# A change to a kernel

A Trainium2 kernel in raw Bass. Each change is traced through the code before it is run; then its result is given, and at the end why.

## The reference

~~~python
import numpy as np
import jax
import jax.numpy as jnp
def _softmax(x, axis=-1):
    return jax.nn.softmax(x, axis=axis)
def _gelu(x):
    return jax.nn.gelu(x, approximate=True)
def _silu(x):
    return jax.nn.silu(x)
def _sigmoid(x):
    return jax.nn.sigmoid(x)
def _layernorm(x, axis=-1, eps=1e-05):
    m = jnp.mean(x, axis=axis, keepdims=True)
    v = jnp.var(x, axis=axis, keepdims=True)
    return (x - m) / jnp.sqrt(v + eps)
def _scatter_add(tgt, idx, src, axis=0):
    return tgt.at[idx].add(src)
def _segment_sum(src, seg, n):
    return jax.ops.segment_sum(src, seg, n)
kernel_name = 'mk_adj_resnorm_d1_adj_r2_c253b2'
def setup_inputs(seed: int=0):
    np.random.seed(seed)
    _w = jnp.asarray
    def _rec_inputs():
        import jax
        import jax.numpy as jnp
        _gk = jax.random.key(seed)
        x = -0.0005207 + 1.001 * jax.random.normal(jax.random.fold_in(_gk, 1), (8192, 128), jnp.float32)
        _w = (1.0 + jnp.arange(8192, dtype=jnp.float32)) ** (-0.5)
        _w = _w / _w.mean()
        _pij = jnp.clip(0.00195312 * _w[:, None] * _w[None, :], 0.0, 1.0)
        _a = jax.random.uniform(jax.random.fold_in(_gk, 2), (8192, 8192)) < _pij
        adj = _a.astype(jnp.int32)
        return (x, adj)
    x, adj = _rec_inputs()
    def _L0_gnn_setup():
        import jax, jax.numpy as jnp
        import numpy as np
        ALPHA = 0.2
        MASK_VAL = -9000000000000000.0
        key = jax.random.key(seed)
        k1, k2, k3, k4 = jax.random.split(key, 4)
        N, Fin, Fout = (4096, 128, 128)
        h = jax.random.normal(k1, (N, Fin), dtype=jnp.float32)
        adj = jax.random.randint(k2, (N, N), 0, 2, dtype=jnp.int32)
        W = jax.random.normal(k3, (Fin, Fout), dtype=jnp.float32) * 0.06
        a = jax.random.normal(k4, (2 * Fout, 1), dtype=jnp.float32) * 0.06
        return {'h': h, 'adj': adj, 'W': W, 'a': a}
    _L0_gnn_all = _L0_gnn_setup()
    _L0_gnn_in = {k: v for k, v in _L0_gnn_all.items() if k in ('W', 'a')}
    del _L0_gnn_all
    return {'x': x, 'adj': adj, 'L0_gnn_W': _L0_gnn_in['W'], 'L0_gnn_a': _L0_gnn_in['a']}
def reference(x, adj, L0_gnn_W, L0_gnn_a):
    import jax
    import jax.numpy as jnp
    def _L0_gnn_ref(h, adj, W, a):
        import jax, jax.numpy as jnp
        import numpy as np
        ALPHA = 0.2
        MASK_VAL = -9000000000000000.0
        Fout = W.shape[1]
        Wh = h @ W
        a1, a2 = (a[:Fout, 0], a[Fout:, 0])
        e = (Wh @ a1)[:, None] + (Wh @ a2)[None, :]
        e = jnp.where(e > 0, e, ALPHA * e)
        e = jnp.where(adj > 0, e, MASK_VAL)
        attention = jax.nn.softmax(e, axis=1)
        h_prime = attention @ Wh
        return jax.nn.elu(h_prime)
    x = _layernorm(x + _L0_gnn_ref(x, adj, L0_gnn_W, L0_gnn_a), axis=-1)
    return x
_drawn_inputs = setup_inputs
def setup_inputs(seed=0):
    import zlib
    import numpy as np
    out = dict(_drawn_inputs(seed))
    spreads = {}
    factors = {}
    for name, (base, spread) in spreads.items():
        noise = np.random.default_rng([zlib.crc32(name.encode()), seed]).standard_normal(out[name].shape)
        drawn = base * np.exp(spread * noise) if base else spread * noise
        out[name] = jnp.asarray(drawn.astype(out[name].dtype))
    for name, factor in factors.items():
        out[name] = (out[name] * factor).astype(out[name].dtype)
    return out
~~~

## The kernel

This version passes the check below. Parts that the changes do not touch are left out, as marked.

~~~python
from contextlib import ExitStack
import concourse.bass as bass
from concourse import mybir
ALU = mybir.AluOpType
ACT = mybir.ActivationFunctionType
F32 = mybir.dt.float32
F16 = mybir.dt.float16
I32 = mybir.dt.int32
U8 = mybir.dt.uint8
F8 = mybir.dt.float8e4
AX = mybir.AxisListType
P = 128
LEAK = 0.2
LN_EPS = 1e-5
TINY = 1e-30
V_TOP = 16384.0
MASKED = -9e15
NARROW = 8.0
def gat_kernel(nc, x, adj, W, a, out):
    N, D = x.shape
    assert D == P and N % 512 == 0
    RB = 4
    GROUP = RB * P
    NG = N // GROUP
    NC = N // P
    UC = 2
    SC = 4
    SLABS = NC // SC
    RING = 4
    MB = 4
    KB = 2
    KL = 6
    TB = 2
    LATE_PAIRS = 10
    PAIR_LEAD = 4
    FIRST_SPLIT = 2
    SPLIT_BLOCKS = RB
    WARM = 10
    EARLY = 1
    DB = 4
    SIDE_BITS = ((0x01010101, 0x02020202), (0x04040404, 0x08080808))
    ODD_SCALE = 0.25
    STEEP = 1e30
    IB = 4
    PB = 4
    AHEAD = 2
    TAIL = PB
    PACK_LEAD = 5
    NORM_LEAD = 7
    FIRST_DMA = 16
    FIRST_LONG = 10
    PACK_RAMP, NORM_RAMP = SLABS + 4, SLABS + 5
    C1 = D + 1
    CW = D + 2
    X_FIRST = 10
    SP_LOADS = 20
    VQ = NC // SC
    SLAB = SC * GROUP
    with ExitStack() as ctx:
        def sb(name, shape, dt):
            return ctx.enter_context(nc.sbuf_tensor(name, shape, dt))
        def ps(name, shape, dt):
            return ctx.enter_context(nc.psum_tensor(name, shape, dt))
        def sem(name):
            return ctx.enter_context(nc.semaphore(name))
        slabs = sb("slabs", [P, RING * SLAB], I32)
        slab = [slabs[:, k * SLAB:(k + 1) * SLAB].rearrange("p (q h m) -> p q h m", q=2, h=2) for k in range(RING)]
        mask_bytes = [sb(f"mask{k}", [P, SLAB], U8) for k in range(MB)]
        mask = [m[:, :].rearrange("p (q m h) -> p q h m", q=2, h=2) for m in mask_bytes]
        mask_ints = [m[:, :].bitcast(I32).rearrange("p (q w) -> p q w", q=2) for m in mask_bytes]
        W8 = SLAB // 8
        packed = [sb(f"packed{k}", [P, W8], I32)[:, :] for k in range(KB)]
        values = sb("values", [P, NC * 4 * C1], F16)
        V = values[:, :].rearrange("p (c k w) -> p c k w", k=4, w=C1)
        s_row = sb("s_row", [P, N], F32)
        neg_t = sb("neg_t", [P, NC], F32)
# ... lines 77 to 86 left out
        assert 2 * PB * W4 <= NC * CW
        assert N <= RING * SLAB and 2 * N <= NC * 2 * C1
        adj_row = slabs[:, 0:N]
        cap = adj_row.bitcast(F32)
# ... lines 91 to 96 left out
        rest_part = rest_words[:, :].rearrange("p (r w) -> p r w", w=C1)
        assert SC == RB and 2 * SC * C1 >= 2 * GROUP
        def prods(m):
            room = (v_words[:, (m + 2) * QW:(m + 3) * QW] if m + 2 < VQ else
                    x_turned[:, :] if m + 2 == VQ else rest_words[:, :]
                    ).rearrange("p (k c w) -> p k c w", c=SC, w=C1)
            return [room[:, k] for k in range(room.shape[1])]
        spare = sb("spare", [P, 1], F32)
        neg_max = sb("neg_max", [P, 1], F32)
# ... lines 106 to 110 left out
        WIDE_Q = range(1, VQ)
        QW = SC * 2 * C1
        s_lines = sb("s_lines", [NC, P], F32)
        s_line = nc.dram_tensor("s_line", (NC, P), F32)
# ... lines 115 to 126 left out
        T_MAX, WH_MAX, T_MIN_NEG, T_NEG, T_NEG_LEAK, WH_INV, TO_TOP, TO_MEAN, RANGE, NARROW_F, TO_TOP_ODD = (
# ... lines 128 to 137 left out
        def pos_words(g, k):
            return (words if g else first_words)[:, k * W4:(k + 1) * W4]
        def neg_words(g, k):
            return pos_words(g, PB + k)
        def sides(words_of):
            return words_of.rearrange("p (c q w) -> p q c w", c=SC, q=2)
        neg_part, mix = (scratch[:, k * RB * C1:(k + 1) * RB * C1].rearrange("p (r w) -> p r w", w=C1)
                         for k in range(2))
# ... lines 146 to 155 left out
        veps = sb("veps", [P, RB], F32)
        rstd = sb("rstd", [P, RB], F32)
        psT = [ps(f"psT{k}", [P, GROUP], F32) for k in range(4)]
        turned = [psT[k][:, 0:GROUP // 2].bitcast(F16).rearrange("p (c m) -> p c m", c=SC) for k in range(TB)]
        turned_words = [psT[k][:, 0:GROUP // 2].bitcast(I32).rearrange("p (c w) -> p c w", c=SC) for k in range(TB)]
        swung = [m.bitcast(F16).rearrange("p (c w) -> p c w", c=SC) for m in swung_words]
        def by_dma(e):
            return e >= FIRST_DMA
        def pe_turns(e):
            return e + 1
        def dma_turns(e):
            k = e - FIRST_DMA
            return k % DB, k // DB + 1
        def turned_mask(n):
            e = n // 2
            if by_dma(e):
                return swung_words[dma_turns(e)[0]].rearrange("p (c w) -> p c w", c=SC)
            return turned_words[(pe_turns(e) - 1) % TB]
        def wait_turned(eng, e):
            if by_dma(e):
                slot, uses = dma_turns(e)
                eng.wait_ge(swung_landed[slot], 16 * uses)
            else:
                eng.wait_ge(psT_ready, pe_turns(e))
        def pack_slot(e):
            return e % KB if e < FIRST_LONG else KB + (e - FIRST_LONG) % KL
        def pack_slot_used_by(e):
            if e < FIRST_LONG:
                return e - KB
            return e - KL if e >= FIRST_LONG + KL else -1
        def turned_last(e):
            return max(d for d in range(e) if not by_dma(d) and pe_turns(d) == pe_turns(e) - TB)
        def pairs_ahead_of(p):
            return [e for e in range(1, NG * SLABS // 2)
                    if not by_dma(e) and (2 * e - 1 if e <= LATE_PAIRS else max(2 * LATE_PAIRS, 2 * e - PAIR_LEAD)) == p]
        def split_block(g, r):
            return g >= FIRST_SPLIT and r < SPLIT_BLOCKS
        def up_to(n, lead, ramp):
            return min(NG * SLABS, n + 1 + min(lead, AHEAD + max(0, n - ramp)))
        acc = [ps(f"acc{r}", [P, 512], F32) for r in range(RB)]
        neg_acc = [psT[r][:, :] for r in range(SPLIT_BLOCKS)]
        p_xt = [psT[2 * k][:, :] for k in range(2)]
        p_srow = psT[1][:, :]
        p_lines = acc[0][0:NC, 0:P]
        p_stat = acc[1][0:3, 0:P]
        p_tops = acc[2][:, 0:3]
        p_mean = psT[3][:, 0:D]
        p_wh = [[acc[2 * k][:, 0:2 * CW], acc[2 * k + 1][:, 0:2 * CW]] for k in range(2)]
        w_in_landed = sem("w_in_landed")
        a_in_landed = sem("a_in_landed")
        x_landed = [sem(f"x_landed{k}") for k in range(NG)]
        slab_landed = [sem(f"slab_landed{k}") for k in range(RING)]
        x_res_landed = sem("x_res_landed")
        swung_landed = [sem(f"swung_landed{k}") for k in range(DB)]
        out_stored = sem("out_stored")
        consts_ready = sem("consts_ready")
        wt_ready = sem("wt_ready")
        wt_copied = sem("wt_copied")
        mean_taken = sem("mean_taken")
        xt_ready = sem("xt_ready")
        xt_copied = sem("xt_copied")
        wh_ready = sem("wh_ready")
        wh_dve = sem("wh_dve")
        wh_act = sem("wh_act")
        lines_turned = sem("lines_turned")
        lines_ready = sem("lines_ready")
        lines_stored = sem("lines_stored")
        srow_landed = sem("srow_landed")
        srow_ready = sem("srow_ready")
        srow_copied = sem("srow_copied")
        gmax_ready = sem("gmax_ready")
        dve_step = sem("dve_step")
        pmax_in = sem("pmax_in")
        tops_turned = sem("tops_turned")
        tops_found = sem("tops_found")
        pmax_out = sem("pmax_out")
# ... lines 232 to 282 left out
        def path_of(eng):
            eng.wait_ge(narrow_ready, 1)
            return eng.value_load(narrow[0:1, 0:1], min_val=0, max_val=1)
        def load_slab(eng, n):
            g, m, k = n // SLABS, n % SLABS, n % RING
            for q in range(2):
                eng.dma_start(slab[k][:, q, :, :], adj_pairs[:, 2 * g + q, :, m * SC * P:(m + 1) * SC * P]
                              ).then_inc(slab_landed[k], 16)
        block = ctx.enter_context(nc.Block())
        @block.sync
        def _(sp):
# ... lines 294 to 304 left out
            with sp.If(path_of(sp) == 1):
# ... lines 306 to 309 left out
                sp.wait_ge(wt_ready, 3)
                for e in range(FIRST_DMA, NG * SLABS // 2):
                    if by_dma(e):
                        slot, uses = dma_turns(e)
# ... lines 314 to 317 left out
            with sp.Else():
                for k in range(RING):
                    sp.wait_ge(slab_landed[k], 32)
                sp.wait_ge(mask_ready, AHEAD)
                sp.dma_start(adj_row, adj_rows[:, 0, :]).then_inc(row_landed, 16)
                with sp.Fori(1, NC) as i:
# ... lines 324 to 333 left out
        def _(pool):
# ... lines 335 to 337 left out
            nc.gpsimd.affine_select(out=ident[:, :], in_=ident[:, :], compare_op=ALU.not_equal, fill=1.0,
                                    base=0, pattern=[[-1, P]], channel_multiplier=1).then_inc(consts_ready, 1)
            pool.wait_ge(consts_ready, 1)
            nc.gpsimd.tensor_copy(ident_h[:, :], ident[:, :]).then_inc(consts_ready, 1)
# ... lines 342 to 344 left out
            def products_of(m):
                cs = slice(m * SC, (m + 1) * SC)
                for prod, q in zip(prods(m), (q1, q2)):
                    nc.gpsimd.tensor_tensor(prod, wh[:, cs, 0:C1],
                                            q[:, cs].unsqueeze(2).broadcast_to([P, SC, C1]), ALU.mult
                                            ).then_inc(prod_ready, 1)
# ... lines 351 to 356 left out
            def rows(m):
                return m.unsqueeze(2).broadcast_to([P, RB, D])
            def number(k, shape):
                ap = numbers[:, k:k + 1]
                return ap.unsqueeze(2).broadcast_to(shape) if len(shape) == 3 else ap.broadcast_to(shape)
            tt = nc.gpsimd.tensor_tensor
            full, few = [P, RB, D], [P, RB]
            STEPS = 7
            def epilogue(g):
                base = 2 + g * STEPS
                n = [0]
                def chain(ins):
                    ins.then_inc(pool_step, 1)
                    n[0] += 1
                    pool.wait_ge(pool_step, base + n[0])
                pool.wait_ge(inverse_ready, 2 * g + 2)
                chain(tt(fill[:, :, :], mean_wh[:, :].unsqueeze(1).broadcast_to(full), rows(empty[:, :]), ALU.mult))
# ... lines 374 to 399 left out
                    tt(rstd[:, one], veps[:, one], numbers[:, 2:3], ALU.pow).then_inc(rstd_ready, 1)
            with pool.Else():
                pool.wait_ge(mv_ready, NG)
                tt(veps[:, :], mv[:, :, 1], number(1, few), ALU.add).then_inc(pool_step, 1)
                pool.wait_ge(pool_step, done + 1)
                tt(rstd[:, :], veps[:, :], number(2, few), ALU.pow).then_inc(rstd_ready, 1)
        @block.scalar
        def _(act):
            act.dma_start(w_in[:, 0:D], W).then_inc(w_in_landed, 16)
            act.dma_start(a_in[:, :], a.rearrange("(k p) o -> p (k o)", p=P),
                          allow_slow_non_contiguous=True).then_inc(a_in_landed, 16)
            def turn_x(g):
                act.wait_ge(xt_ready, g + 1)
                if g >= 2:
                    act.wait_ge(wh_ready, g - 1)
                nc.scalar.copy(x_t[g % 2][:, :], p_xt[g % 2]).then_inc(xt_copied, 1)
            def half_sign(n, q):
                if q == 0:
                    act.wait_ge(slab_landed[n], 32)
                ins = nc.scalar.activation(mask[n][:, q], slab[n][:, q], ACT.Sign)
                if q == 1:
                    ins.then_inc(mask_ready, 1)
            def keep_wh(g):
                act.wait_ge(wh_ready, g + 1)
                half = p_wh[g % 2][1].rearrange("p (c w) -> p c w", w=CW)
                nc.scalar.copy(wh[:, g * RB + 2:(g + 1) * RB, :], half).then_inc(wh_act, 1)
            turn_x(0)
            turn_x(1)
            keep_wh(0)
            for g in range(2, NG):
                turn_x(g)
                if g == 3:
                    act.wait_ge(srow_ready, 1)
                    nc.scalar.copy(s_row[:, 0:GROUP], p_srow).then_inc(srow_copied, 1)
                keep_wh(g - 1)
                if g == 9:
                    half_sign(0, 0)
                if g == 12:
                    half_sign(0, 1)
            keep_wh(NG - 1)
            act.wait_ge(lines_turned, 1)
            nc.scalar.copy(s_lines[:, :], p_lines).then_inc(lines_ready, 1)
            def normalize(n):
                act.wait_ge(slab_landed[n % RING], 32 * (n // RING + 1))
                if n >= MB:
                    act.wait_ge(pack_ready, n - MB + 1)
                nc.scalar.activation(mask[n % MB], slab[n % RING], ACT.Sign).then_inc(mask_ready, 1)
            def load_next(n):
                if SP_LOADS <= n < NG * SLABS - RING:
                    act.wait_ge(mask_ready, n + 1)
                    load_slab(act, n + RING)
            normalize(1)
            act.wait_ge(bias_ready, 2)
            nc.scalar.activation(q1[:, :], neg_t[:, :], ACT.Exp, bias=stat[:, T_NEG], scale=-1.0).then_inc(q_ready, 1)
            nc.scalar.activation(q2[:, :], neg_t[:, :], ACT.Exp, bias=stat[:, T_NEG_LEAK], scale=-LEAK).then_inc(q_ready, 1)
            def factors():
                act.wait_ge(z_ready, 2)
                nc.scalar.activation(alpha[:, :], zmin[:, :], ACT.Exp).then_inc(q_ready, 1)
                nc.scalar.activation(beta[:, :], zmax[:, :], ACT.Exp, scale=-1.0).then_inc(q_ready, 1)
            def high_values(m):
                if m == 0:
                    act.wait_ge(qs_ready, 4)
                if m - 2 in WIDE_Q:
                    act.wait_ge(low_parts, m - 1)
                for k, q in enumerate((q1, q2)):
                    if m in WIDE_Q and k < len(prods(m)):
                        act.wait_ge(prod_ready, 2 * (m - WIDE_Q[0]) + k + 1)
                        ins = nc.scalar.copy(V[:, m * SC:(m + 1) * SC, 2 * k, :], prods(m)[k])
                    else:
                        for c in range(m * SC, (m + 1) * SC):
                            ins = nc.scalar.activation(V[:, c, 2 * k, :], wh[:, c, 0:C1], ACT.Copy, scale=q[:, c:c + 1])
                    ins.then_inc(high_act, 1)
            act.wait_ge(xt_ready, NG)
            high_values(0)
            def compare(g, m, n):
                if n >= IB:
                    act.wait_ge(pos_ready, 2 * (n - IB + 1))
                for c in range(SC // 2, SC):
                    ins = nc.scalar.activation(above[m % IB][:, c * GROUP:(c + 1) * GROUP],
                                               s_row[:, g * GROUP:(g + 1) * GROUP], ACT.Relu,
                                               bias=steep_t[:, m * SC + c:m * SC + c + 1], scale=STEEP)
                ins.then_inc(above_act, 1)
            act.wait_ge(srow_copied, 1)
            act.wait_ge(steep_ready, 1)
            def evacuate(g):
                if type(g) is not int or g > 0:
                    act.wait_ge(total_ready, g)
                for r in range(RB):
                    if r < RB - 1:
                        act.wait_ge(sums_done, (RB - 1) * g + r + 1)
                    else:
                        act.wait_ge(slab_used, SLABS * g + SLABS)
                    i = g * RB + r
                    below = neg_acc[r][:, C1:2 * C1] if split_block(g, r) else acc[r][:, 2 * C1:3 * C1]
                    nc.scalar.activation(neg_part[:, r, :], below, ACT.Copy, scale=beta[:, i:i + 1]).then_inc(part_ready, 1)
                    nc.scalar.activation(rest_part[:, r, :], acc[r][:, C1:2 * C1], ACT.Copy,
                                         scale=alpha[:, i:i + 1]).then_inc(part_ready, 1)
            def elu(g):
                act.wait_ge(h_ready, g + 1)
                nc.scalar.activation(hpos[:, :, :], h[:, :, :], ACT.Relu).then_inc(elu_parts, 1)
                nc.scalar.activation(hneg[:, :, :], h[:, :, :], ACT.Relu, scale=-1.0).then_inc(elu_parts, 1)
                act.wait_ge(elu_parts, 3 * g + 2)
                nc.scalar.activation(hneg[:, :, :], hneg[:, :, :], ACT.Exp, scale=-1.0).then_inc(elu_parts, 1)
            def store(g):
                act.wait_ge(y_ready, g + 1)
                act.dma_start(out_rows[:, bass.ds(g * RB, RB), :], y_out[:, :, :]).then_inc(out_stored, 16)
            def load_res(g):
                if type(g) is not int or g > 0:
                    act.wait_ge(res_ready, g)
                act.dma_start(x_res[:, :, :], x_rows[:, bass.ds(g * RB, RB), :]).then_inc(x_res_landed, 16)
            def group(g, first):
                if g == 1:
                    act.wait_ge(srow_landed, 16)
                for m in range(SLABS):
                    if first and m:
                        high_values(m)
                    if first and m == 3:
                        factors()
                    if m == 9 and not first:
                        elu(g - 1)
                    if m == 1 and g > 1:
                        store(g - 2)
                    if m == 3 and not first:
                        evacuate(g - 1)
                        load_res(g - 1)
                    compare(g, m, g * SLABS + m)
                    n = g * SLABS + m
                    for i in range(up_to(n - 1, NORM_LEAD, NORM_RAMP), up_to(n, NORM_LEAD, NORM_RAMP)):
                        normalize(i)
                        load_next(i - 1)
            def general_rows(i):
                act.wait_ge(scores_ready, i + 1)
                nc.scalar.activation(score, score, ACT.Exp, bias=neg_max[:, 0:1]).then_inc(probs_ready, 1)
            def general_group(g):
                load_res(g)
                for r in range(RB):
                    general_rows(g * RB + r)
                elu(g)
                store(g)
            def lower_sums(r):
                act.wait_ge(sums_done, (RB - 1) * (NG - 1) + r + 1)
                i = (NG - 1) * RB + r
                below = neg_acc[r][:, C1:2 * C1] if split_block(NG - 1, r) else acc[r][:, 2 * C1:3 * C1]
                nc.scalar.activation(neg_part[:, r, :], below, ACT.Copy, scale=beta[:, i:i + 1]).then_inc(part_ready, 1)
                nc.scalar.activation(rest_part[:, r, :], acc[r][:, C1:2 * C1], ACT.Copy,
                                     scale=alpha[:, i:i + 1]).then_inc(part_ready, 1)
            def lower_exp(r):
                act.wait_ge(tail_h, r + 1)
                nc.scalar.activation(hneg[:, r, :], h[:, r, :], ACT.Relu, scale=-1.0).then_inc(tail_exp, 1)
                act.wait_ge(tail_exp, 2 * r + 1)
                nc.scalar.activation(hneg[:, r, :], hneg[:, r, :], ACT.Exp, scale=-1.0).then_inc(tail_exp, 1)
            def last_group(g):
                for r in range(RB):
                    act.wait_ge(last_step, 2 * RB + r + 1)
                    nc.scalar.activation(hneg[:, r, :], hneg[:, r, :], ACT.Exp).then_inc(elu_parts, 1)
                for r in range(0, RB, 2):
                    act.wait_ge(y_ready, g + r + 2)
                    act.dma_start(out_rows[:, g * RB + r:g * RB + r + 2, :], y_out[:, r:r + 2, :]).then_inc(out_stored, 16)
            with act.If(path_of(act) == 1):
                group(0, True)
                for g in range(1, NG):
                    group(g, False)
                store(NG - 2)
                load_res(NG - 1)
                act.wait_ge(total_ready, NG - 1)
# ... lines 565 to 578 left out
        def _(dve):
            chained = [0]
            def link(ins):
                ins.then_inc(dve_step, 1)
                chained[0] += 1
                dve.wait_ge(dve_step, chained[0])
# ... lines 585 to 588 left out
            nc.vector.tensor_copy(w_in[:, D + 1:CW], p_srow[:, 0:1]).then_inc(wt_copied, 1)
            def pack(n):
                e = n // 2
                pair = packed[pack_slot(e)]
                low, high = mask_ints[n % MB][:, 0, :], mask_ints[n % MB][:, 1, :]
                dve.wait_ge(mask_ready, n + 1)
                if n % 2 == 0:
                    if pack_slot_used_by(e) >= 0:
                        wait_turned(dve, pack_slot_used_by(e))
                    nc.vector.scalar_tensor_tensor(pair, high, 1, low, ALU.logical_shift_left,
                                                   ALU.bitwise_or).then_inc(pack_ready, 1)
                else:
                    dve.wait_ge(pack_ready, n)
                    nc.vector.scalar_tensor_tensor(pair, low, 2, pair, ALU.logical_shift_left,
                                                   ALU.bitwise_or).then_inc(join_step, 1)
                    dve.wait_ge(join_step, e + 1)
                    nc.vector.scalar_tensor_tensor(pair, high, 3, pair, ALU.logical_shift_left,
                                                   ALU.bitwise_or).then_inc(pack_ready, 1)
            def compare(g, c0, m):
                for c in range(SC // 2):
                    ins = nc.vector.tensor_scalar(above[m % IB][:, c * GROUP:(c + 1) * GROUP],
                                                  s_row[:, g * GROUP:(g + 1) * GROUP],
                                                  neg_t[:, c0 + c:c0 + c + 1], 255.0, ALU.is_gt, ALU.mult)
                ins.then_inc(above_dve, 1)
            def keep_wh(g):
                dve.wait_ge(wh_ready, g + 1)
                half = p_wh[g % 2][0].rearrange("p (c w) -> p c w", w=CW)
                nc.vector.tensor_copy(wh[:, g * RB:g * RB + 2, :], half).then_inc(wh_dve, 1)
            def largest_wh(g):
                dve.wait_ge(wh_dve, g + 1)
                dve.wait_ge(wh_act, g + 1)
                nc.vector.tensor_reduce(gmax[:, g:g + 1], wh[:, g * RB:(g + 1) * RB, 0:D], AX.XY, ALU.max,
                                        apply_absolute_value=True).then_inc(gmax_ready, 1)
            for g in range(NG):
                keep_wh(g)
                largest_wh(g)
                if g == 3:
                    dve.wait_ge(wh_dve, 1)
                    dve.wait_ge(wh_act, 1)
                    link(nc.vector.tensor_scalar(neg_t[:, 0:EARLY * SC], wh[:, 0:EARLY * SC, D], -1.0, None, ALU.mult))
                if g == 11:
                    dve.wait_ge(srow_copied, 1)
                    compare(0, 0, 0)
                if g == 13:
                    pack(0)
            nc.vector.tensor_reduce(stat[:, 0:1], wh[:, :, D], AX.X, ALU.max).then_inc(pmax_in, 1)
            nc.vector.tensor_reduce(stat[:, 2:3], wh[:, :, D], AX.X, ALU.min, negate=True).then_inc(pmax_in, 1)
            dve.wait_ge(gmax_ready, NG)
            nc.vector.tensor_reduce(stat[:, 1:2], gmax[:, :], AX.X, ALU.max).then_inc(pmax_in, 1)
            nc.vector.tensor_scalar(steep_t[:, :], wh[:, :, D], STEEP, None, ALU.mult).then_inc(steep_ready, 1)
            link(nc.vector.tensor_scalar(neg_t[:, EARLY * SC:], wh[:, EARLY * SC:, D], -1.0, None, ALU.mult))
            dve.wait_ge(tops_turned, 1)
            nc.vector.tensor_reduce(tops[:, :], p_stat, AX.X, ALU.max).then_inc(tops_found, 1)
            dve.wait_ge(pmax_out, 1)
            link(nc.vector.tensor_copy(stat[:, 3:6], p_tops))
            nc.vector.tensor_scalar(stat[:, T_NEG], stat[:, T_MAX], -1.0, None, ALU.mult).then_inc(bias_ready, 1)
            nc.vector.tensor_scalar(stat[:, T_NEG_LEAK], stat[:, T_MAX], -LEAK, None, ALU.mult).then_inc(bias_ready, 1)
            link(nc.vector.tensor_scalar(wh_max[:, :], stat[:, WH_MAX], TINY, None, ALU.max))
            link(nc.vector.reciprocal(stat[:, WH_INV], wh_max[:, :]))
            nc.vector.tensor_scalar(stat[:, TO_TOP_ODD], stat[:, WH_INV], V_TOP * ODD_SCALE, None, ALU.mult)
            link(nc.vector.tensor_scalar(stat[:, TO_TOP], stat[:, WH_INV], V_TOP, None, ALU.mult))
            link(nc.vector.tensor_scalar(wh[:, :, D], wh[:, :, D], 0.0, wh_max[:, 0:1], ALU.mult, ALU.add))
            dve.wait_ge(q_ready, 2)
            for odd, top in ((0, TO_TOP), (1, TO_TOP_ODD)):
                for q in (q1, q2):
                    cols = q[:, :].rearrange("p (d k c) -> p k d c", k=2, c=SC)[:, odd]
                    nc.vector.tensor_scalar(cols, cols, stat[:, top], None, ALU.mult).then_inc(qs_ready, 1)
            dve.wait_ge(qs_ready, 4)
            def low_values(m):
                cs = slice(m * SC, (m + 1) * SC)
                for k, q in enumerate((q1, q2)):
                    dve.wait_ge(high_act, 2 * m + k + 1)
                    if m in WIDE_Q and k < len(prods(m)):
                        ins = nc.vector.tensor_tensor(V[:, cs, 2 * k + 1, :], prods(m)[k], V[:, cs, 2 * k, :], ALU.subtract)
                    else:
                        for c in range(m * SC, (m + 1) * SC):
                            ins = nc.vector.scalar_tensor_tensor(V[:, c, 2 * k + 1, :], wh[:, c, 0:C1], q[:, c:c + 1],
                                                                 V[:, c, 2 * k, :], ALU.mult, ALU.subtract)
                ins.then_inc(low_parts, 1)
            def take_mean():
                dve.wait_ge(wt_ready, 3)
                nc.vector.tensor_scalar(mean_wh[:, :], p_mean, stat[:, TO_MEAN], None, ALU.mult).then_inc(mean_taken, 1)
            def row_factors():
                nc.vector.tensor_scalar(z08[:, :], wh[:, :, D + 1], stat[:, T_MAX], 1.0 - LEAK, ALU.add,
                                        ALU.mult).then_inc(z_step, 1)
                dve.wait_ge(z_step, 1)
                nc.vector.tensor_scalar(zmin[:, :], z08[:, :], 0.0, None, ALU.min).then_inc(z_ready, 1)
                nc.vector.tensor_scalar(zmax[:, :], z08[:, :], 0.0, None, ALU.max).then_inc(z_ready, 1)
            link(nc.vector.tensor_tensor(stat[:, RANGE], stat[:, T_MAX], stat[:, T_MIN_NEG], ALU.add))
            nc.vector.tensor_scalar(stat[:, TO_MEAN], stat[:, WH_INV], 1.0 / N, None, ALU.mult).then_inc(dve_step, 1)
# ... lines 679 to 683 left out
            def split(g, n):
                dve.wait_ge(above_dve, n + 1)
                dve.wait_ge(above_act, n + 1)
                wait_turned(dve, n // 2)
                if n >= PB:
                    dve.wait_ge(slab_used, n - PB + 1)
                for q in range(2):
                    nc.vector.scalar_tensor_tensor(sides(pos_words(g, n % PB))[:, q], turned_mask(n), SIDE_BITS[n % 2][q],
                                                   sides(above_words[n % IB])[:, q], ALU.bitwise_and,
                                                   ALU.bitwise_and).then_inc(pos_ready, 1)
            def rest(g, n):
                for q in range(2):
                    dve.wait_ge(pos_ready, 2 * n + q + 1)
                    ins = nc.vector.scalar_tensor_tensor(sides(neg_words(g, n % PB))[:, q], turned_mask(n),
                                                         SIDE_BITS[n % 2][q], sides(pos_words(g, n % PB))[:, q],
                                                         ALU.bitwise_and, ALU.bitwise_xor)
                ins.then_inc(neg_ready, 1)
# ... lines 701 to 704 left out
                    upper = nc.vector.scalar_tensor_tensor(mix[:, r, :], acc[r][:, 0:C1], alpha[:, i:i + 1],
                                                           neg_part[:, r, :], ALU.mult, ALU.add)
                    if split_block(g, r):
                        upper.then_inc(mix_half, 1)
                        dve.wait_ge(mix_half, (g - FIRST_SPLIT) * SPLIT_BLOCKS + r + 1)
                        nc.vector.scalar_tensor_tensor(mix[:, r, :], neg_acc[r][:, 0:C1], beta[:, i:i + 1],
                                                       mix[:, r, :], ALU.mult, ALU.add).then_inc(mix_ready, 1)
                    else:
                        upper.then_inc(mix_ready, 1)
            def total(g):
                dve.wait_ge(mix_ready, RB * g + RB)
                nc.vector.tensor_tensor(mix[:, :, :], mix[:, :, :], rest_part[:, :, :], ALU.add).then_inc(total_ready, 1)
                dve.wait_ge(total_ready, g + 1)
            def invert(g):
                dve.wait_ge(mix_ready, RB * g + RB)
                nc.vector.tensor_scalar(empty[:, :], mix[:, :, D], 0.0, None, ALU.is_equal).then_inc(inverse_ready, 1)
                nc.vector.scalar_tensor_tensor(den[:, :], mix[:, :, D], 0.0, mix[:, :, D], ALU.is_equal,
                                               ALU.add).then_inc(den_ready, 1)
                dve.wait_ge(den_ready, g + 1)
                nc.vector.reciprocal(rden[:, :], den[:, :]).then_inc(inverse_ready, 1)
            def statistics(g):
                dve.wait_ge(res_ready, g + 1)
                for r in range(RB):
                    nc.vector.bn_stats(bn[:, r, :], h[:, r, :]).then_inc(bn_done, 1)
            def aggregate():
                for r in range(RB):
                    ins = nc.vector.bn_aggr(mv[:, r, :], bn[:, r, :])
                ins.then_inc(mv_ready, 1)
            def group(g, first, last=False):
                for m in range(SLABS):
                    n = g * SLABS + m
                    if m == 2 and not first:
                        combine(g - 1)
                    if m == 11 and not first:
                        dve.wait_ge(bn_done, RB * g)
                    if not first:
                        split(g, n)
                    if m + 1 < SLABS:
                        compare(g, (m + 1) * SC, m + 1)
                    elif not last:
                        if first:
                            dve.wait_ge(srow_landed, 16)
                        compare(g + 1, 0, 0)
                    for i in range(up_to(n - 1, PACK_LEAD, PACK_RAMP), up_to(n, PACK_LEAD, PACK_RAMP)):
                        pack(i)
                    if first:
                        if m:
                            low_values(m)
                        split(g, n)
                    rest(g, n)
                    if first and m == 0:
                        row_factors()
                    if first and m == SLABS - 1:
                        take_mean()
                    if not first:
                        if m == 2:
                            total(g - 1)
                        if m == 3:
                            invert(g - 1)
                        if m == 10:
                            statistics(g - 1)
                        if m == 11:
                            aggregate()
            def general_turns(i, first, out_of):
                with dve.Fori(0, NC // RB) as q:
                    dve.wait_ge(turn_ready, i * (NC // RB) + q + 1)
                    out_of(q).then_inc(turn_copied, 1)
            def general_rows(i):
                step = 3 * i
                dve.wait_ge(row_landed, 16 * (i + 1))
                nc.vector.tensor_scalar(cap, adj_row, 0.0, -0.5, ALU.is_gt, ALU.add)
                nc.vector.tensor_scalar(leaky[:, :], t_row, wh[:, bass.ds(i, 1), D + 1], None,
                                        ALU.add).then_inc(score_step, 1)
                dve.wait_ge(score_step, step + 1)
                nc.vector.scalar_tensor_tensor(leaky[:, :], leaky[:, :], LEAK, leaky[:, :], ALU.mult,
                                               ALU.max).then_inc(score_step, 1)
                dve.wait_ge(score_step, step + 2)
                nc.vector.scalar_tensor_tensor(score, cap, -2.0 * MASKED, leaky[:, :], ALU.mult,
                                               ALU.min).then_inc(score_step, 1)
                dve.wait_ge(score_step, step + 3)
                nc.vector.tensor_reduce(neg_max[:, :], score, AX.X, ALU.max, negate=True).then_inc(scores_ready, 1)
                general_turns(i + 1, False, lambda q: nc.vector.tensor_copy(x_t[0][:, :], p_xt[0]))
            def general_sums(g):
                for r in range(RB):
                    i = g * RB + r
                    general_rows(i)
                    dve.wait_ge(sums_ready, i + 1)
                    nc.vector.tensor_copy(mix[:, r, :], acc[0][:, 0:C1]).then_inc(mix_ready, 1)
            def general_group(g):
                general_sums(g)
                invert(g)
                statistics(g)
                dve.wait_ge(bn_done, RB * g + RB)
                nc.vector.tensor_copy(spare[:, :], neg_max[:, :])
                aggregate()
            tail = [0]
            def mark(ins):
                ins.then_inc(tail_step, 1)
                tail[0] += 1
                return tail[0]
            def finish(r, b, e):
                ahead, behind = r < RB, 0 <= b < RB
# ... lines 807 to 816 left out
                if behind:
                    dve.wait_ge(tail_exp, 2 * b + 2)
                    raised = mark(nc.vector.scalar_tensor_tensor(hpos[:, b, :], hneg[:, b, :], -1.0, h[:, b, :],
                                                                 ALU.add, ALU.max))
                if ahead:
                    dve.wait_ge(tail_step, upper)
# ... lines 823 to 851 left out
                if ahead:
                    dve.wait_ge(tail_step, max(scaled, filled))
                    nc.vector.tensor_scalar(h[:, r, :], fill[:, r, :], rscale[:, one], None, ALU.mult).then_inc(tail_h, 1)
                if e >= 0:
# ... lines 856 to 860 left out
            def last_group(g):
# ... lines 862 to 873 left out
                for r in range(RB):
                    dve.wait_ge(last_step, RB + r + 1)
                    nc.vector.tensor_scalar(hneg[:, r, :], h[:, r, :], 0.0, None, ALU.min).then_inc(last_step, 1)
                for r in range(RB):
                    dve.wait_ge(elu_parts, 3 * g + r + 1)
                    nc.vector.scalar_tensor_tensor(hpos[:, r, :], hneg[:, r, :], -1.0, h[:, r, :],
                                                   ALU.add, ALU.max).then_inc(last_step, 1)
                dve.wait_ge(x_res_landed, 16 * (g + 1))
                for r in range(RB):
# ... lines 883 to 919 left out
        def _(pe):
# ... lines 921 to 925 left out
            def turn_x(g):
                pe.wait_ge(x_landed[g], 16)
                if g >= 2:
                    pe.wait_ge(xt_copied, g - 1)
                for r in range(RB):
                    ins = nc.tensor.transpose(p_xt[g % 2][:, r * P:(r + 1) * P], x_nat[g][:, r, :], ident[:, :])
                ins.then_inc(xt_ready, 1)
            def project_x(g):
                pe.wait_ge(xt_copied, g + 1)
                if g >= 2:
                    pe.wait_ge(wh_dve, g - 1)
                    pe.wait_ge(wh_act, g - 1)
                for r in range(RB):
                    ins = mm(p_wh[g % 2][r // 2][:, (r % 2) * CW:(r % 2 + 1) * CW], x_t[g % 2][:, r * P:(r + 1) * P],
                             w_in[:, :], start=True, stop=True)
                ins.then_inc(wh_ready, 1)
            def turn_s():
                pe.wait_ge(wh_dve, 1)
                pe.wait_ge(wh_act, 1)
                for r in range(RB):
                    ins = nc.tensor.transpose(p_srow[:, r * P:(r + 1) * P], wh[:, r, D + 1:CW].broadcast_to([P, P]),
                                              ident[:, :])
                ins.then_inc(srow_ready, 1)
# ... lines 949 to 962 left out
            project_x(NG - 1)
            pe.wait_ge(wh_dve, NG)
            pe.wait_ge(wh_act, NG)
            pe.wait_ge(xt_copied, NG)
            nc.tensor.transpose(p_lines, wh[:, :, D + 1], ident[:, :]).then_inc(lines_turned, 1)
            pe.wait_ge(srow_copied, 1)
            EARLY_SUMS = NC // 2
            SUMS_AHEAD = 4
            def sum_values(chunks):
                for c in chunks:
                    ins = mm(p_mean, ones[:, :], wh[:, c, 0:D], start=(c == 0), stop=(c == NC - 1))
                if chunks[-1] == NC - 1:
                    ins.then_inc(wt_ready, 1)
            def transposes(e):
                pe.wait_ge(pack_ready, 2 * e + 2)
                if e >= TB:
                    pe.wait_ge(neg_ready, 2 * turned_last(e) + 2)
                for c in range(SC):
                    ins = nc.tensor.transpose(turned[(pe_turns(e) - 1) % TB][:, c, :],
                                              packed[pack_slot(e)].bitcast(F16)[:, c * P:(c + 1) * P], ident_h[:, :])
                ins.then_inc(psT_ready, 1)
            def one_block(g, m, pos, neg, c, r, start, stop):
# ... lines 985 to 987 left out
                ins = mm(acc[r][:, 0:2 * C1], pos[:, at:at + P], values_of[:, 0:2, :],
                         start=start, stop=stop and apart, skip_group_check=True)
                if apart:
                    return mm(neg_acc[r][:, 0:2 * C1], neg[:, at:at + P], values_of[:, 2:4, :],
                              start=start, stop=stop, skip_group_check=True)
                for k in (2, 3):
                    ins = mm(acc[r][:, 2 * C1:3 * C1], neg[:, at:at + P], values_of[:, k, :],
                             start=False, stop=stop and k == 3, skip_group_check=True)
                return ins
            def last_products(g):
                for r in range(RB):
                    for m in range(SLABS - TAIL, SLABS):
                        if r == 0:
                            pe.wait_ge(neg_ready, g * SLABS + m + 1)
                        pos, neg = (pick(g, m % PB).bitcast(F8) for pick in (pos_words, neg_words))
                        for c in range(SC):
                            ins = one_block(g, m, pos, neg, c, r, False, m == SLABS - 1 and c == SC - 1)
                    ins.then_inc(sums_done, 1)
            def products(g, m, taken):
                pos, neg = (pick(g, m % PB).bitcast(F8) for pick in (pos_words, neg_words))
                by_chunk = [(c, r) for c in range(SC) for r in range(RB)]
                by_block = [(c, r) for r in range(RB) for c in range(SC)]
                begins, ends = m == 0, m == SLABS - 1
                for c, r in by_block if begins or ends else by_chunk:
                    start, stop = begins and c == 0, ends and c == SC - 1
                    if start and taken is not None:
                        pe.wait_ge(mix_ready, taken + r)
                    ins = one_block(g, m, pos, neg, c, r, start, stop)
                    if stop and r < RB - 1:
                        ins.then_inc(sums_done, 1)
                ins.then_inc(slab_used, 1)
            def step(p):
                g, m = p // SLABS, p % SLABS
                if p + AHEAD < SLABS and EARLY_SUMS + p * SC < NC:
                    sum_values(range(EARLY_SUMS + p * SC, EARLY_SUMS + (p + 1) * SC))
                for e in pairs_ahead_of(p):
                    transposes(e)
                if p < SLABS:
                    pe.wait_ge(low_parts, p + 1)
                pe.wait_ge(neg_ready, p + 1)
                products(g, m, RB * g - RB + 1 if g and m == 0 else None)
            QUADS = NC // RB
            def general_t():
                for q in range(QUADS):
                    if q:
                        pe.wait_ge(turn_copied, q)
                    for k in range(RB):
                        c = q * RB + k
                        ins = nc.tensor.transpose(p_xt[0][:, k * P:(k + 1) * P],
                                                  neg_t[:, c:c + 1].broadcast_to([P, P]), ident[:, :])
                    ins.then_inc(turn_ready, 1)
            def general_rows(i):
                pe.wait_ge(probs_ready, i + 1)
                for q in range(QUADS):
                    pe.wait_ge(turn_copied, (i + 1) * QUADS + q)
                    for k in range(RB):
                        c = q * RB + k
                        ins = nc.tensor.transpose(p_xt[0][:, k * P:(k + 1) * P], score[:, c * P:(c + 1) * P],
                                                  ident[:, :])
                    ins.then_inc(turn_ready, 1)
                    pe.wait_ge(turn_copied, (i + 1) * QUADS + q + 1)
                    if q == 0 and not (type(i) is int and i == 0):
                        pe.wait_ge(mix_ready, i)
                    for k in range(RB):
                        c = q * RB + k
                        ins = mm(acc[0][:, 0:C1], x_t[0][:, k * P:(k + 1) * P], wh[:, c, 0:C1],
                                 start=(c == 0), stop=(c == NC - 1))
                ins.then_inc(sums_ready, 1)
# ... lines 1056 to 1063 left out
            with pe.If(path == 1):
                for p in range(NG * SLABS - TAIL):
                    step(p)
                last_products(NG - 1)
# ... lines 1068 to 1074 left out
_INS = ["x", "adj", "L0_gnn_W", "L0_gnn_a"]
def kernel(**inputs):
# ... lines 1077 to 1082 left out
    for name in _INS:
        a = _np.ascontiguousarray(inputs[name])
        arrays[f"in_{name}_dram"] = a
        args.append(nc.dram_tensor(f"in_{name}_dram", a.shape, _mybir.dt.from_np(a.dtype), kind="ExternalInput").ap())
    shape = inputs["x"].shape
    args.append(nc.dram_tensor("out_0_dram", shape, _mybir.dt.float32, kind="ExternalOutput").ap())
    gat_kernel(nc, *args)
    r = _run(nc, [arrays], core_ids=[0])
    return r.results[0]["out_0_dram"]
~~~

## The check

Each version is built for the chip and then run in the instruction-level simulator with its race detector on. The run must end, and the outputs must be finite and agree with the reference within bounds. A version can fail by a data race, a semaphore race, a deadlock, NaN or inf, wrong values, a read of memory that it has not written, or a refusal by the build. The simulator fills memory that was never written with NaN and refuses most reads of bytes that still belong to an earlier tile.

## Change 1, to the kernel above

~~~diff
--- before.py
+++ after.py
@@ -36,7 +36,7 @@
     FIRST_SPLIT = 2
     SPLIT_BLOCKS = RB
     WARM = 10
-    EARLY = 1
+    EARLY = 2
     DB = 4
     SIDE_BITS = ((0x01010101, 0x02020202), (0x04040404, 0x08080808))
     ODD_SCALE = 0.25
@@ -434,9 +434,12 @@
                 keep_wh(g - 1)
                 if g == 9:
                     half_sign(0, 0)
-                if g == 12:
+                if g == 11:
                     half_sign(0, 1)
+                if g == 13:
+                    half_sign(1, 0)
             keep_wh(NG - 1)
+            half_sign(1, 1)
             act.wait_ge(lines_turned, 1)
             nc.scalar.copy(s_lines[:, :], p_lines).then_inc(lines_ready, 1)
             def normalize(n):
@@ -448,7 +451,7 @@
                 if SP_LOADS <= n < NG * SLABS - RING:
                     act.wait_ge(mask_ready, n + 1)
                     load_slab(act, n + RING)
-            normalize(1)
+            normalize(2)
             act.wait_ge(bias_ready, 2)
             nc.scalar.activation(q1[:, :], neg_t[:, :], ACT.Exp, bias=stat[:, T_NEG], scale=-1.0).then_inc(q_ready, 1)
             nc.scalar.activation(q2[:, :], neg_t[:, :], ACT.Exp, bias=stat[:, T_NEG_LEAK], scale=-LEAK).then_inc(q_ready, 1)
@@ -623,12 +626,14 @@
                 keep_wh(g)
                 largest_wh(g)
                 if g == 3:
-                    dve.wait_ge(wh_dve, 1)
-                    dve.wait_ge(wh_act, 1)
+                    dve.wait_ge(wh_dve, 2)
+                    dve.wait_ge(wh_act, 2)
                     link(nc.vector.tensor_scalar(neg_t[:, 0:EARLY * SC], wh[:, 0:EARLY * SC, D], -1.0, None, ALU.mult))
-                if g == 11:
+                if g == 8:
                     dve.wait_ge(srow_copied, 1)
                     compare(0, 0, 0)
+                if g == 11:
+                    compare(0, SC, 1)
                 if g == 13:
                     pack(0)
             nc.vector.tensor_reduce(stat[:, 0:1], wh[:, :, D], AX.X, ALU.max).then_inc(pmax_in, 1)
@@ -739,7 +744,9 @@
                         dve.wait_ge(bn_done, RB * g)
                     if not first:
                         split(g, n)
-                    if m + 1 < SLABS:
+                    if first and m == 0:
+                        pass
+                    elif m + 1 < SLABS:
                         compare(g, (m + 1) * SC, m + 1)
                     elif not last:
                         if first:
~~~

### Trace

1. The diff, hunk by hunk.
 - `EARLY` goes 1 to 2: `neg_t[:, 0:EARLY*SC]` and the later `neg_t[:, EARLY*SC:]` now divide at column 8, not 4.
 - ACT preamble: `half_sign(0, 1)` moves from g 12 to g 11. `half_sign(1, 0)` is added at g 13, and `half_sign(1, 1)` after `keep_wh(NG - 1)`. Touches `slab[1]`, `mask[1]`, `slab_landed[1]`, `mask_ready`.
 - ACT: the `normalize(1)` after the preamble becomes `normalize(2)`. Touches `slab[2]`, `mask[2]`, `mask_ready`.
 - DVE preamble: the waits before the early `neg_t` go to 2. `compare(0, 0, 0)` moves to g 8, and `compare(0, SC, 1)` is added at g 11. Touches `above[0]`, `above[1]`, `above_dve`.
 - DVE `group`: at `first and m == 0` the compare is skipped.

2. Sizes: N = 8192, NC = 64, SC = 4, SLABS = 16, NG = 16, RING = MB = IB = 4, AHEAD = 2, SLAB = 2048.

3. Early `neg_t`. Does the wider slice read `wh` before it is written? Columns 0 to 7 of `wh` are groups 0 and 1. DVE writes chunks 0, 1, 4, 5 and ACT writes 2, 3, 6, 7. `dve.wait_ge(wh_dve, 2)` and `dve.wait_ge(wh_act, 2)` cover both groups. DVE has issued `keep_wh(1)` before g 3, and ACT issues `keep_wh(1)` at its g 2. At ACT's g 3 it waits on `srow_ready`, which `turn_s` raises after only `wh_dve` 1 and `wh_act` 1. No cycle is visible, though the PE loop that places `turn_s` is partly left out. `link` waits on `dve_step` before anything else on DVE, so the later compares see the new columns.

4. Early compares. `compare(0, 0, 0)` at g 8 reads `s_row[:, 0:512]` behind `srow_copied` 1, and `neg_t` columns 0 and 1. `compare(0, SC, 1)` at g 11 reads `neg_t` columns 4 and 5, inside the widened slice, and writes `above[1]`. The order in `above_dve` is 1 for m 0 and 2 for m 1. In the group, m = 0 skips, and m = 1 issues `compare(0, 8, 2)` giving 3. `split(0, 0)` waits for 1 and `split(0, 1)` for 2, so the count agrees with the chunks. Last trip of the first group: m = 15 issues `compare(1, 0, 0)`, the 17th, and `split(1, 16)` waits for 17. The declaration of `above` is left out, so whether its bytes are shared with a preamble buffer is not settled here.

5. `half_sign` for slab 1. Its q = 0 call has `act.wait_ge(slab_landed[1], 32)`, and both halves of `slab[1]` arrive under that semaphore. `mask[1]` has no earlier reader. The increment hangs only on q = 1, so after `half_sign(0,1)` `mask_ready` is 1 and after `half_sign(1,1)` it is 2. The first increment stands for mask 0 and the second for mask 1, and `pack(0)` at DVE's g 13 waits for 1. This part is consistent.

6. `normalize(2)` before the group. It waits `slab_landed[2] >= 32`, skips the `pack_ready` wait since 2 < MB, writes `mask[2]`, and takes `mask_ready` to 3. Does the group's own loop start after it? The lines are `for i in range(up_to(n - 1, NORM_LEAD, NORM_RAMP), up_to(n, NORM_LEAD, NORM_RAMP))`, with `up_to` = `min(NG * SLABS, n + 1 + min(lead, AHEAD + max(0, n - ramp)))`. NORM_RAMP is 21.
 - n = 0: lower `up_to(-1)` = 0 + min(7, 2) = 2, upper `up_to(0)` = 1 + 2 = 3. The loop runs i = 2.
 - n = 1: the range is 3 to 4, so i = 3.
 - n = 15: the range is 17 to 18, so i = 17.
 AHEAD is not altered by the diff. So `normalize(2)` is issued a second time in `group(0, True)` at m = 0. Before the change the preamble made masks 0 and 1 and the loop began at 2; now the preamble makes 0, 1 and 2 and the loop still begins at 2.

7. What the second `normalize(2)` meets. It writes all of `mask[2]` again. Its reader is `pack(2)`, which DVE issues at m = 0 of the first group: PACK range at n = 0 is `up_to(-1)` = 2 to `up_to(0)` = 3. `pack(2)` waits `dve.wait_ge(mask_ready, n + 1)`, that is 3, which the first `normalize(2)` already satisfies. Does some other wait order the second write with that read? On ACT between the two calls stand `bias_ready` 2, `xt_ready`, `qs_ready` 4, `srow_copied`, `steep_ready` and `narrow_ready`. All those whose producers are visible are raised before DVE enters its group, so none follows `pack(2)`. Inside `normalize(2)` no `pack_ready` wait applies. On the DVE side nothing waits for `mask_ready` 4 before `pack(2)` reads `mask_ints[2]`. The ACT write and the DVE read of `mask[2]` are therefore unordered. The bytes rewritten would be equal if `slab[2]` is unchanged, but the accesses remain a race.

8. Count skew that follows. The second run takes `mask_ready` to 4 while `mask[3]` is unwritten. `pack(3)` waits for 4 and can read `mask[3]` before `normalize(3)`, which is ACT's fifth increment. The skew is one for every later slab: `pack(n)` is released one normalize early. On a lead schedule that could read unwritten or old mask bytes.

9. Slab reload. ACT's `load_next` waits `mask_ready >= n + 1` before overwriting `slab[n % RING]`. For n = 20, 21 is now reached by `normalize(19)`, but `load_next(20)` is issued behind `normalize(20)` and `normalize(21)` on the same queue. With the skew the wait proves only that `normalize(19)` completed, so the DMA into `slab[0]` is not ordered by semaphore behind ACT's read there. SP's waits for the earlier slabs are left out and are not guessed.

10. Does anything stop instead? Every `mask_ready` wait is met early rather than late, and `normalize(n >= 4)` waits `pack_ready >= n - 3`, which packing still delivers. No hang arises from the surplus increment. All visible increments of `mask_ready` come from ACT in order, so no two sources compete for one wait.

11. Weighing. The compare and `neg_t` changes close on printed waits. The repeated `normalize(2)` does not: it writes `mask[2]` beside `pack(2)`'s read on every schedule that takes the narrow path, and its extra count releases `pack(3)` and later packs early. Stale mask bytes or wrong values would be secondary to that unordered access. The forecast is a data race on the mask buffers, or on a slab released one count early.

Verdict before the run: it fails with a data race (chance of passing: 4 in 100).

### Result

The version read memory that it had not written, or went out of bounds.

~~~text
RuntimeError: Attempt to read data for sbuf tensor mask3 (id: 10) accessed memory that's uninitialized
~~~

## Trying a fix

Steps 6 and 8 found it: the refused `mask3` is the unwritten mask that the repeated `normalize(2)` lets `pack(3)` read. The loop must start at 3. The same slip leaves the general path's `mask_ready` wait at `AHEAD`, not covering `normalize(2)`'s read of `slab[2]` before `adj_row` lands.

~~~diff
--- before.py
+++ after.py
@@ -319,5 +319,5 @@
                 for k in range(RING):
                     sp.wait_ge(slab_landed[k], 32)
-                sp.wait_ge(mask_ready, AHEAD)
+                sp.wait_ge(mask_ready, AHEAD + 1)
                 sp.dma_start(adj_row, adj_rows[:, 0, :]).then_inc(row_landed, 16)
                 with sp.Fori(1, NC) as i:
@@ -528,5 +528,5 @@
                     compare(g, m, g * SLABS + m)
                     n = g * SLABS + m
-                    for i in range(up_to(n - 1, NORM_LEAD, NORM_RAMP), up_to(n, NORM_LEAD, NORM_RAMP)):
+                    for i in range(max(AHEAD + 1, up_to(n - 1, NORM_LEAD, NORM_RAMP)), up_to(n, NORM_LEAD, NORM_RAMP)):
                         normalize(i)
                         load_next(i - 1)
~~~

At n = 0 the range becomes 3 to 3, which is empty, and at n = 1 it is 3 to 4, so each mask adds one to `mask_ready` and `pack(3)` waits for `normalize(3)`. The dropped `load_next(1)` did nothing. The general wait for 3 is met, since `normalize(2)` precedes the branch. What remains is the left-out placement of `above`, whose earlier writes might meet a shared buffer; that risk looks small. Chance of passing: 85 in 100.

The patched version passed the check.

The pass confirms the narrow path with `normalize(2)` issued once; the patched version was not run on a chip. The loop hunk cures the fault. The one-slab lead ends at m = 0: `normalize(3)` is issued at m = 1, as it was before the change. Deleting the preamble's `normalize(2)` would also cure it, but undo part of the change. The `AHEAD + 1` wait in `sp.Else()` is unproven: the general path was not exercised, and the lines that raise `narrow_ready`, for which `path_of(sp)` waits, are left out, so that wait may already order the read of `slab[2]`.

## Why change 1 failed

The rule comes from the code: the n-th increment of `mask_ready` must stand for mask n - 1, because `pack(n)` waits for n + 1. In the passing kernel the preamble made masks 0 and 1, so a group loop starting at 2 kept it.

A chip could give wrong values (not run): the Trainium skill's overview says engines run in parallel and synchronize only through semaphores, so `pack(3)` could take stale bytes.

The trace in hindsight. Step 8 reached the cause: "`pack(3)` waits for 4 and can read `mask[3]` before `normalize(3)`". Step 11 then ranked it below the `mask[2]` overlap of step 7 and called stale bytes secondary, without following DVE and ACT past m = 0.

The printed code shows the order. `split(0, 0)` waits `above_act` 1, which ACT's `compare` at m = 0 raises just before the repeated `normalize(2)`. From there DVE goes through `rest`, `row_factors` and one `compare` to `pack(3)`, and no printed wait on that route asks for anything after the repeat. ACT must still issue `high_values(1)` and a `compare` before `normalize(3)`. Step 8's "unwritten or old mask bytes" could have been settled: slab 3 is the first use of `mask3` as a mask, so at that point the likelier failure was a read of unwritten bytes.

Step 7's unordered `mask[2]` access agrees with the printed waits, yet the run reported `mask3`. The slab reload skew of step 9 is also sound by the counts. The patched version has neither, since each slab is normalized once.

To carry over. When a change moves work on a slab out of a loop into a preamble, recompute the loop's first index and recount the shared semaphore: an extra increment can let the next consumer's wait pass before its buffer is written for it.
